# A change to a kernel

A Trainium2 kernel in raw Bass. Each change is traced through the code before it is run; then its result is given, and at the end why.

## The inputs

From the reference program:

~~~python
kernel_name = 'mk_prb_d2_jaxref_r8_37a456'
~~~

The reference program's inputs, by name, type and shape:

~~~text
L0_attn_x: float32 [32, 256, 128]
L0_attn_Wq: float32 [128, 128]
L0_attn_Wk: float32 [128, 128]
L0_attn_Wv: float32 [128, 128]
L0_attn_Wo: float32 [128, 128]
L0_ffn_gate_w: float32 [12, 128]
L0_ffn_expert_bias: float32 [12]
L0_ffn_w1: float32 [8, 256, 128]
L0_ffn_w2: float32 [8, 128, 256]
L1_attn_Wq: float32 [4, 128, 128]
L1_attn_Wk: float32 [4, 128, 128]
L1_attn_Wv: float32 [4, 128, 128]
L1_attn_Wg: float32 [4, 128, 128]
L1_attn_Wo: float32 [4, 128, 128]
L1_attn_W1: float32 [4, 128, 256]
L1_attn_W2: float32 [4, 256, 128]
L1_attn_ln_scale: float32 [128]
L1_attn_ln_bias: float32 [128]
L1_attn_gn_scale: float32 [4, 128]
L1_attn_gn_bias: float32 [4, 128]
L1_ffn_gate_w: float32 [8, 128]
L1_ffn_w_up: float32 [8, 384, 128]
L1_ffn_w_down: float32 [8, 128, 192]
L1_ffn_sg_gate: float32 [192, 128]
L1_ffn_sg_up: float32 [192, 128]
L1_ffn_sg_down: float32 [128, 192]
~~~

## The kernel

This version passes the check below. Parts that the changes do not touch are left out, as marked.

~~~python
from contextlib import ExitStack
import numpy as np
import concourse.bass as bass
from concourse import mybir
P = 128
F32 = mybir.dt.float32
F32R = mybir.dt.float32r
BF16 = mybir.dt.bfloat16
I32 = mybir.dt.int32
U32 = mybir.dt.uint32
ALU = mybir.AluOpType
ACT = mybir.ActivationFunctionType
AX = mybir.AxisListType
T = 256
NB = 2
TOK = NB * T
NT = TOK // P
D = 128
H0, DH0 = 16, 8
H1, DH1, L1 = 8, 16, 4
HG, HR = 4, 32
RM, RS = 24, 26
SPLITS = [("k", 0), ("k", 1), ("q", 0), ("q", 1), ("k", 2), ("k", 3), ("q", 2), ("q", 3)]
SPLIT_BANK = [0, 2, 1, 3] * 2
E0, EALL0 = 8, 12
E1 = 8
BLK = 384
EPS = 1e-5
BIG = -1e30
EARLY = 5
HEAD_LAYER = 1
HEAD_STEPS = 9
BODY_STEPS = 57
class Sig:
    def __init__(self, sem, per_pass):
        self.sem, self.per_pass = sem, per_pass
    def at(self, it, n):
        return it * self.per_pass + n
def shape_constants():
    def bf16_bits(t):
        return (t.view(np.uint32) >> 16).astype(np.uint16)
# ... lines 42 to 51 left out
    def factors(high, low, scale=1.0):
        hi, lo = np.isin(row, high), np.isin(row, low)
        return (np.stack([hi * 1.0 - lo, lo * 1.0], 1) * scale).astype(f)
# ... lines 55 to 78 left out
    c["iota"] = np.tile(np.arange(16, dtype=f)[None, None], (P, NT, 1)).reshape(P, NT * 16)
# ... lines 80 to 89 left out
def program(nc, x, out, w):
    passes = x.shape[0] // TOK
    with ExitStack() as ctx:
        def sb(name, shape, dt=F32):
            return ctx.enter_context(nc.sbuf_tensor(name, shape, dt))
        sigs = {}
        def sig(name, per_pass):
            sigs[name] = Sig(ctx.enter_context(nc.semaphore(name)), per_pass)
            return sigs[name]
        W = {n: sb("s_" + n, list(a.shape), a.dtype) for n, a in w.items()}
# ... lines 100 to 124 left out
        Kg = sb("Kg", [P, 2, TOK])
        with nc.sbuf_tensor("Kr", [P, H0, TOK], F32R) as Kr:
# ... lines 127 to 129 left out
        mx = sb("mx", [P, NB, 2, H0, 1])
        NPR = 8
        Pr = sb("Pr", [P, NPR, BLK])
        Osb = sb("Osb", [P, 4, TOK])
        On = sb("On", [P, 4, TOK])
        rc = sb("rc", [P, T])
        th = sb("th", [P, 2, TOK])
        hf = sb("hf", [P, 4, TOK])
        x1 = sb("x1", [P, NT, D])
        X = sb("X", [P, NT, D])
# ... lines 140 to 145 left out
        Z = Osb[:, 2:4]
# ... lines 147 to 150 left out
        bank = [ctx.enter_context(nc.psum_tensor(f"bank{i}", [P, 512], F32)) for i in range(8)]
        weights_in = ctx.enter_context(nc.semaphore("weights_in"))
        set_up = ctx.enter_context(nc.semaphore("set_up"))
        fold_ps = ctx.enter_context(nc.semaphore("fold_ps"))
# ... lines 155 to 171 left out
        NLN = NB * (1 + 2 * L1)
# ... lines 173 to 180 left out
        gap_ready = sig("gap_ready", 1)
        tanh_ready = sig("tanh_ready", 1)
        kq0_ps = sig("kq0_ps", len(SPLITS))
        high_ready = sig("high_ready", len(SPLITS))
        split_ready = sig("split_ready", len(SPLITS))
        v_ps = sig("v_ps", 1)
        k_ready = sig("k_ready", H0)
        v_ready = sig("v_ready", 1)
        NP1 = 12
        rows_ps = sig("rows_ps", NB * NP1)
        rows_max = sig("rows_max", NB * NP1)
        maxT_ps = sig("maxT_ps", NB)
        max_wide = sig("max_wide", NB)
        max_high = sig("max_high", 2 * NB)
        max_split = sig("max_split", 2 * NB)
        q_shifted = sig("q_shifted", 2 * NB)
        cols_ps = sig("cols_ps", NB * H0)
        exp_ready = sig("exp_ready", NB * H0)
        NG = NB * H0 // 4
# ... lines 200 to 208 left out
        hid_ready = sig("hid_ready", 2 * E0)
# ... lines 210 to 218 left out
        LB = L1 * NB
# ... lines 220 to 229 left out
        KD, KA = 5, 3
# ... lines 231 to 244 left out
        z_weighed = sig("z_weighed", LB)
        z_ready = sig("z_ready", LB)
        wo_ps = sig("wo_ps", LB)
        ffh_ps = sig("ffh_ps", LB)
        gelu_ready = sig("gelu_ready", LB)
        w2_ps = sig("w2_ps", LB)
        mx_wide = Pr[:, 0:3].rearrange("p n c -> p (n c)")[:, 0:2 * H0 * HR]
        pieces = []
        def couple(a, c):
            return [("gate", a, c), ("up", a, c + 1)]
        base = 3 * (E1 // 2)
        for pair in range(E1 // 2):
            if pair == 0:
# ... lines 258 to 270 left out
        def slot(l, s):
            i = sum(len(layer) for layer in plan[:l]) + s
            last = l == L1 - 1 and s == len(plan[l]) - 1
            return pieces[starts[i]:len(pieces) if last else starts[i + 1]]
        def down_blocks(e):
            pair, odd = (e // 2, e % 2)
            a = 3 * pair + odd
            b = 3 * pair + 2 if e < E1 else base + 1
            return [(a, 2 * e), (b, 2 * e + 1)]
        A_bank = [bank[0], bank[2]]
        B_bank = [bank[1], bank[3]]
        late = []
        for e in range(EARLY, E0 - 1):
            late += [("up", e, 0), ("up", e, 1), ("down", e, 0), ("down", e, 1)]
        late = late[:3] + [late[4], late[3], late[5]] + late[6:] if len(late) > 4 else late
        late_at = [-1, -1, 2, 4, 7, 12, 15, 18]
        def late_pieces(n):
            return [piece for piece, at in zip(late, late_at) if at == n]
        def item(n):
            b, i = n // NP1, n % NP1
            g, j = i // 3, i % 3
            return (b, 0, g, HG * g, HG) if j == 0 else (b, 1, g, HG * g + 2 * (j - 1), 2)
        def half(b):
            return slice(b * T, (b + 1) * T)
        def tiles(b):
            return range(2 * b, 2 * b + 2)
        def pair_view(t):
            return t[:, 0:TOK].rearrange("p (q t) -> p q t", q=2)
# ... lines 299 to 303 left out
            def load(p):
                sp.dma_start(x_in[:], x[bass.ds(p * TOK, TOK), :].rearrange("(k p) c -> p k c", p=P)).then_inc(x_loaded.sem, 16)
            def store(p):
                sp.wait_ge(out_ready.sem, out_ready.at(p, 1))
                sp.dma_start(out[bass.ds(p * TOK, TOK), :].rearrange("(k p) c -> p k c", p=P), X[:]).then_inc(stored.sem, 16)
                sp.wait_ge(stored.sem, stored.at(p, 16))
                sp.sem_inc(out_free.sem, 1)
# ... lines 311 to 318 left out
        def _(pe):
            mm = nc.tensor.matmul
            pe.wait_ge(weights_in, 16 * len(w))
            for l in range(L1):
                mm(bank[l][:, 0:P], W["wvT1"][:, l * P:(l + 1) * P], W["centre"][:, :], start=True, stop=True).then_inc(fold_ps, 1)
            pe.wait_ge(set_up, 3)
            def transposes(dst, col, src, tiles):
                for j, k in enumerate(tiles):
                    last = nc.tensor.transpose(dst[:, col + j * P:col + (j + 1) * P], src[:, k, :], W["ident"][:, :])
                return last
            def by_token(dst, lhs, rhs_blocks, tiles, col=0):
                for i, k in enumerate(tiles):
                    n = len(rhs_blocks)
                    for j in range(n):
                        last = mm(dst[:, col + i * P:col + (i + 1) * P], lhs[j][:, k * P:(k + 1) * P], rhs_blocks[j],
                                  start=(j == 0), stop=(j == n - 1))
                return last
            def four_heads(dst, col, values, probs, first, second):
                for r in range(4):
                    mm(dst[32 * r:32 * r + 32, col:col + T], values[r][0], probs[r][:, first:first + T], start=True, stop=False, skip_group_check=True)
                for r in range(4):
                    last = mm(dst[32 * r:32 * r + 32, col + P:col + T], values[r][1], probs[r][:, second:second + P], start=False, stop=True,
                              skip_group_check=True)
                return last
            def up0(p, e, m):
                if e:
                    pe.wait_ge(hid_ready.sem, hid_ready.at(p, 2 * e + m - 1))
                c = (2 * e + m) * P
                mm(bank[4 + m][:, :], W["w1"][:, c:c + P], xnT0[:, :], start=True, stop=True).then_inc(up_ps.sem, 1)
            def down0(p, e, b):
                pe.wait_ge(hid_ready.sem, hid_ready.at(p, 2 * e + 2))
                if e or b:
                    pe.wait_ge(down_added.sem, down_added.at(p, NB * e + b))
                else:
                    pe.wait_ge(logits0_read.sem, logits0_read.at(p, 1))
                by_token(bank[6], [hf[:, 2 * (e % 2) + m] for m in range(2)],
                         [W["w2"][:, (2 * e + m) * P:(2 * e + m + 1) * P] for m in range(2)], tiles(b), b * T).then_inc(down_ps.sem, 1)
# ... lines 356 to 389 left out
                    up0(nxt, a, c)
                else:
                    down0(nxt, a, c)
            def project0(p, parts):
                for j in parts:
                    kind, g = SPLITS[j]
                    if j >= 4:
                        pe.wait_ge(split_ready.sem, split_ready.at(p, j - 3))
                    dst = bank[SPLIT_BANK[j]]
                    if kind == "k":
                        for b in range(NB):
                            mm(dst[:, half(b)], W["pos_rows"][:, :].bitcast(BF16), W["pos"][:, :].bitcast(BF16), start=(b == 0), stop=False,
                               skip_group_check=True)
                    mm(dst[:, :], W["w" + kind][:, g * P:(g + 1) * P], xnT0[:, :], start=(kind == "q"), stop=True,
                       skip_group_check=True).then_inc(kq0_ps.sem, 1)
                if 7 in parts:
                    by_token(bank[7], [xnT0], [W["wv"][:, :]], range(NT)).then_inc(v_ps.sem, 1)
            def first_block(it):
                def run_late(n):
                    for kind, e, c in late_pieces(n):
                        (up0 if kind == "up" else down0)(it, e, c)
                run_late(-1)
                for n in range(NB * NP1):
                    b, t_tile, g, h, cnt = item(n)
                    if n < NP1:
                        pe.wait_ge(k_ready.sem, k_ready.at(it, h + cnt))
                        pe.wait_ge(split_ready.sem, split_ready.at(it, 5 if n == 0 else 7 if g < 3 else 8))
                    if n >= 3:
                        pe.wait_ge(rows_max.sem, rows_max.at(it, n - 2))
                    dst = bank[n % 3][:, :].rearrange("p (h s) -> p h s", h=cnt)
                    width = P * (1 + t_tile)
                    mm(dst, Qg[:, g, b * T + t_tile * P:b * T + (t_tile + 1) * P],
                       Kr[:, h:h + cnt, b * T:b * T + width], start=True, stop=False, skip_group_check=True)
                    mm(dst[:, :, width - P:width], ident_bf, W["mask_q"][:, 0:cnt * P].bitcast(BF16).rearrange("p (h s) -> p h s", h=cnt),
                       start=False, stop=True, skip_group_check=True).then_inc(rows_ps.sem, 1)
                    run_late(n)
                    if n % NP1 == NP1 - 1:
                        pe.wait_ge(max_wide.sem, max_wide.at(it, b + 1))
                        if b == 0:
                            pe.wait_ge(v_ready.sem, v_ready.at(it, 1))
                        else:
                            pe.wait_ge(max_split.sem, max_split.at(it, 2 * b))
                        for g in range(4):
                            for k in range(2):
                                c = (2 * (g % 2) + k) * P
                                last = nc.tensor.transpose(bank[3 if g < 2 else 7][:, c:c + P],
                                                           mx_wide[:, (4 * k + g) * P:(4 * k + g + 1) * P], W["ident"][:, :])
                        last.then_inc(maxT_ps.sem, 1)
                def weigh(G):
                    b, q = G // 4, G % 4
                    pe.wait_ge(exp_ready.sem, exp_ready.at(it, 4 * G + 4))
                    if G == 0:
                        pe.wait_ge(max_split.sem, max_split.at(it, 2 * NB))
                    if b and q % 2 == 0:
                        pe.wait_ge(pv_copied.sem, pv_copied.at(it, 1 + q // 2))
                    heads = range(4 * q, 4 * q + 4)
                    four_heads(bank[3 if q < 2 else 7], (q % 2) * T,
                               [(Vx[:, 2 * b, h, :], Vx[:, 2 * b + 1, h, :]) for h in heads],
                               [Pr[:, h % NPR] for h in heads], P, 0).then_inc(pv_ps.sem, 1)
                def sum_rows(b, dst):
                    pe.wait_ge(pv_copied.sem, pv_copied.at(it, 2 * b + 2))
                    for q in range(4):
                        last = mm(dst[32 * q:32 * q + 32, 0:T], W["sum_rows"][:, :], Osb[:, q, half(b)], start=True, stop=True)
                    last.then_inc(sums_ps.sem, 1)
                def spread(b, banks):
                    pe.wait_ge(sums_inv.sem, sums_inv.at(it, b + 1))
                    for q in range(4):
                        last = mm(banks[q // 2][:, (q % 2) * T:(q % 2 + 1) * T], W["spread"][:, q * P:(q + 1) * P], rc[:, :], start=True, stop=True)
                        if q % 2:
                            last.then_inc(spread_ps.sem, 1)
                def project(b, dst):
                    pe.wait_ge(o_ready.sem, o_ready.at(it, 2 * b + 2))
                    by_token(dst, [On[:, q] for q in range(4)], [W["wo"][:, q * P:(q + 1) * P] for q in range(4)],
                             tiles(b)).then_inc(y0_ps.sem, 1)
                for G in range(NG):
                    for h in range(4 * (G % 4), 4 * (G % 4) + 4):
                        b = G // 4
                        n = b * H0 + h
                        dst = bank[n % 3]
                        if n >= 3:
                            pe.wait_ge(exp_ready.sem, exp_ready.at(it, n - 2))
                        if n % H0 == 0:
                            pe.wait_ge(q_shifted.sem, q_shifted.at(it, 2 * b + 2))
                        for j in range(2):
                            k0 = b * T + (1 - j) * P
                            mm(dst[:, j * T:(j + 1) * T], Kr[:, h, k0:k0 + P], Qg[:, h // HG, half(b)],
                               start=(j == 0), stop=False, skip_group_check=True)
                        mm(dst[:, P:P + T], ident_bf, W["mask_k"][:, :].bitcast(BF16), start=False, stop=True,
                           skip_group_check=True).then_inc(cols_ps.sem, 1)
                    if G:
                        weigh(G - 1)
                    if G == 1:
                        run_late(NB * NP1)
                    if G == 5:
                        sum_rows(0, bank[4])
                    if G == 6:
                        pe.wait_ge(down_added.sem, down_added.at(it, NB * (E0 - 1)))
                        spread(0, [bank[5], bank[6]])
                    if G == 7:
# ... lines 489 to 498 left out
            def second_block(it, nxt):
                def turn_input(b):
                    pe.wait_ge(xn_ready.sem, xn_ready.at(it, b + 1))
                    transposes(bank[7 - b], 0, xn, tiles(b)).then_inc(xnT_ps.sem, 1)
                def fill(l, s):
                    for piece in slot(l, s):
                        run(piece, it, nxt)
                turn_input(0)
                for l in range(L1):
                    def turn(which, b, dst):
                        n = (2 * l + which) * NB + b + 1
                        pe.wait_ge(ln_ready.sem, ln_ready.at(it, n))
                        transposes(dst, 0, xh, tiles(b)).then_inc(lnT_ps.sem, 1)
# ... lines 512 to 525 left out
                    def gates(b):
                        m = NB * l + b
                        pe.wait_ge(q1_rot.sem, q1_rot.at(it, m + 1))
                        for q in range(2):
                            last = mm(A_bank[b][:, q * T:(q + 1) * T], W["wg1"][:, (2 * l + q) * P:(2 * l + q + 1) * P], hT[:, half(b)], start=True, stop=True)
                        last.then_inc(g_ps.sem, 1)
# ... lines 532 to 544 left out
                    def retain(b, q):
                        m = NB * l + b
                        pe.wait_ge(att_ready.sem, att_ready.at(it, m * H1 + 4 * q + 4))
                        heads = range(4 * q, 4 * q + 4)
                        four_heads(A_bank[b], q * T, [(Vr[:, 2 * b, h, :], Vr[:, 2 * b + 1, h, :]) for h in heads],
                                   [Pr[:, h] for h in heads], 0, T).then_inc(ret_ps.sem, 1)
                    def variances(b):
                        m = NB * l + b
                        pe.wait_ge(ret_copied.sem, ret_copied.at(it, m + 1))
                        for k in range(2):
                            for q in range(2):
                                c = (2 * k + q) * 4
                                last = mm(B_bank[b][:, c:c + 4], sq[:, q, (2 * b + k) * P:(2 * b + k + 1) * P], W["mean_sq"][:, :], start=True, stop=True)
                        last.then_inc(var_ps.sem, 1)
                    def spread_roots(b):
                        m = NB * l + b
                        pe.wait_ge(roots_wide.sem, roots_wide.at(it, m + 1))
                        for q in range(2):
                            for k in range(2):
                                last = nc.tensor.transpose(B_bank[b][:, (2 * q + k) * P:(2 * q + k + 1) * P],
                                                           rsx[:, b, (2 * k + q) * 4:(2 * k + q) * 4 + 4, :].rearrange("p r c -> p (r c)"),
                                                           W["ident"][:, :])
                        last.then_inc(rootsT_ps.sem, 1)
                    def out_project(b):
                        m = NB * l + b
                        pe.wait_ge(z_ready.sem, z_ready.at(it, m + 1))
                        by_token(A_bank[b], [Z[:, q] for q in range(2)],
                                 [W["wo1"][:, (2 * l + q) * P:(2 * l + q + 1) * P] for q in range(2)], tiles(b)).then_inc(wo_ps.sem, 1)
                    def hidden(b):
                        pe.wait_ge(lnT_ready.sem, lnT_ready.at(it, (2 * l + 1) * NB + b + 1))
                        for j in range(2):
                            last = mm(A_bank[b][:, j * T:(j + 1) * T], W["w11"][:, (2 * l + j) * P:(2 * l + j + 1) * P], hT[:, half(b)], start=True, stop=True)
                        last.then_inc(ffh_ps.sem, 1)
                    def last_product(b):
                        pe.wait_ge(gelu_ready.sem, gelu_ready.at(it, NB * l + b + 1))
                        by_token(B_bank[b], [Hh[:, j] for j in range(2)],
                                 [W["w21"][:, (2 * l + j) * P:(2 * l + j + 1) * P] for j in range(2)], tiles(b)).then_inc(w2_ps.sem, 1)
# ... lines 582 to 645 left out
        def _(act):
            A = nc.scalar.activation
            act.wait_ge(weights_in, 16 * len(w))
            act.wait_ge(fold_ps, L1)
            for l in range(L1):
                last = A(wv_c[:, l * P:(l + 1) * P], bank[l][:, 0:P], ACT.Copy)
            last.then_inc(set_up, 1)
            def silu0(p, e, m):
                act.wait_ge(up_ps.sem, up_ps.at(p, 2 * e + m + 1))
                A(hf[:, 2 * (e % 2) + m], bank[4 + m][:, :], ACT.Silu).then_inc(hid_ready.sem, 1)
            def run(piece, p, nxt):
                kind, a, c = piece
                if kind == "gate":
                    act.wait_ge(gate1_ps.sem, gate1_ps.at(p, a + 1))
                    if a >= 2:
                        act.wait_ge(hid1_ready.sem, hid1_ready.at(p, a - 1))
                    A(th[:, a % 2], bank[4][:, :], ACT.Silu).then_inc(silu1_ready.sem, 1)
                elif nxt is None:
                    return
                elif kind == "turn0":
                    act.wait_ge(xnT0_ps.sem, xnT0_ps.at(nxt, 1))
                    A(xnT0[:, :], bank[6][:, :], ACT.Copy).then_inc(xnT0_ready.sem, 1)
                elif kind == "up0":
                    silu0(nxt, a, c)
                    if a == 0 and c == 1:
                        act.wait_ge(gap0_ready.sem, gap0_ready.at(nxt, 1))
                        A(gth[:, :], gd[:, :], ACT.Tanh, scale=0.5).then_inc(tanh0_ready.sem, 1)
            def first_block(it):
                for j in range(len(SPLITS)):
                    kind, g = SPLITS[j]
                    act.wait_ge(kq0_ps.sem, kq0_ps.at(it, j + 1))
                    if j >= 2:
                        act.wait_ge(split_ready.sem, split_ready.at(it, j - 1))
                    bias = W["bias_q"][:, g:g + 1] if kind == "q" else W["bias_k"][:, 0:1]
                    A(th[:, j % 2].bitcast(F32R), bank[SPLIT_BANK[j]][:, :], ACT.Identity, bias=bias,
                      scale=W["split_" + kind][:, 0:1]).then_inc(high_ready.sem, 1)
                act.wait_ge(v_ps.sem, v_ps.at(it, 1))
                A(Vx[:, :, :, 0:DH0], bank[7][:, :].rearrange("p (k h d) -> p k h d", k=NT, h=H0), ACT.Copy).then_inc(v_ready.sem, 1)
                def silu_late(parts):
                    for n in parts:
                        for kind, e, c in late_pieces(n):
                            if kind == "up":
                                silu0(it, e, c)
                def max_highs(b):
                    act.wait_ge(maxT_ps.sem, maxT_ps.at(it, b + 1))
                    for j in range(2):
                        if b == 0:
                            act.wait_ge(split_ready.sem, split_ready.at(it, 7 + j))
                        else:
                            act.wait_ge(q_shifted.sem, q_shifted.at(it, j + 1))
                        A(th[:, j].bitcast(F32R), bank[3 + 4 * j][:, :], ACT.Copy, scale=W["split_m"][:, 0:1]).then_inc(max_high.sem, 1)
                silu_late(range(-1, NP1))
                max_highs(0)
                silu_late(range(NP1, NB * NP1))
                max_highs(1)
                def copy_o(i):
                    act.wait_ge(pv_ps.sem, pv_ps.at(it, 2 * i + 2))
                    b, q = i // 2, 2 * (i % 2)
                    A(Osb[:, q:q + 2, half(b)], pair_view(bank[3 if q == 0 else 7]), ACT.Copy).then_inc(pv_copied.sem, 1)
                for G in range(NG):
                    for n in range(4 * G, 4 * G + 4):
                        act.wait_ge(cols_ps.sem, cols_ps.at(it, n + 1))
                        if n % 4 == 0 and n >= NPR:
                            act.wait_ge(pv_ps.sem, pv_ps.at(it, G - 1))
                        A(Pr[:, n % NPR], bank[n % 3][:, P:P + BLK], ACT.Exp).then_inc(exp_ready.sem, 1)
                    if G in (2, 4, 6):
                        copy_o(G // 2 - 1)
                copy_o(3)
                for m in range(2):
                    silu0(it, E0 - 1, m)
            def second_block(it, nxt):
                def turned_input(b):
                    act.wait_ge(xnT_ps.sem, xnT_ps.at(it, b + 1))
                    A(xnT[:, half(b)], bank[7 - b][:, 0:T], ACT.Copy).then_inc(xnT_ready.sem, 1)
                def fill(l, s):
                    for piece in slot(l, s):
                        run(piece, it, nxt)
                turned_input(0)
                for l in range(L1):
                    def turned(which, b, src):
                        act.wait_ge(lnT_ps.sem, lnT_ps.at(it, (2 * l + which) * NB + b + 1))
                        A(hT[:, half(b)], src[:, 0:T], ACT.Identity, bias=W["ln_b"][:, 0:1], scale=W["ln_s"][:, 0:1]).then_inc(lnT_ready.sem, 1)
                    def values(b):
                        act.wait_ge(v1_ps.sem, v1_ps.at(it, NB * l + b + 1))
                        A(Vr[:, 2 * b:2 * b + 2, :, 0:DH1], bank[7][:, 0:T].rearrange("p (k h d) -> p k h d", k=2, h=H1), ACT.Copy).then_inc(v1_ready.sem, 1)
                    def mask_keys(b):
                        act.wait_ge(k1_sum.sem, k1_sum.at(it, NB * l + b + 1))
                        for h in range(KD, H1):
                            A(Km[:, h, half(b)], Kh[:, half(b)], ACT.Copy, scale=W["head_mask"][:, h:h + 1]).then_inc(k1_act.sem, 1)
                    def gates(b):
                        act.wait_ge(g_ps.sem, g_ps.at(it, NB * l + b + 1))
                        A(Gs[:, :, half(b)], pair_view(A_bank[b]), ACT.Silu).then_inc(g_ready.sem, 1)
                    def scale_gates(b):
                        m = NB * l + b
                        act.wait_ge(g_ready.sem, g_ready.at(it, m + 1))
                        act.wait_ge(q1_ready.sem, q1_ready.at(it, m + 1))
                        act.wait_ge(k1_sum.sem, k1_sum.at(it, m + 1))
                        for j, name in enumerate(("gn_s", "gn_b")):
                            for q in range(2):
                                c = 2 * l + q
                                last = A(qr[:, b, j, q * T:(q + 1) * T], Gs[:, q, half(b)], ACT.Copy, scale=W[name][:, c:c + 1])
                        last.then_inc(g_scaled.sem, 1)
                    def retained(b):
                        act.wait_ge(ret_ps.sem, ret_ps.at(it, 2 * (NB * l + b) + 2))
                        A(sq[:, :, half(b)], pair_view(A_bank[b]), ACT.Square)
                        A(Osb[:, 0:2, half(b)], pair_view(A_bank[b]), ACT.Copy).then_inc(ret_copied.sem, 1)
                    def gelu(b):
                        act.wait_ge(ffh_ps.sem, ffh_ps.at(it, NB * l + b + 1))
                        A(Hh[:, :, half(b)], pair_view(A_bank[b]), ACT.Gelu_apprx_tanh).then_inc(gelu_ready.sem, 1)
                    turned(0, 0, A_bank[0])
# ... lines 756 to 770 left out
                    if l == 0:
                        act.wait_ge(gap_ready.sem, gap_ready.at(it, 1))
                        A(gth[:, :], gd[:, :], ACT.Tanh, scale=0.5).then_inc(tanh_ready.sem, 1)
                    fill(l, 4)
                    retained(0)
# ... lines 776 to 795 left out
        def _(pool):
            G = nc.gpsimd
# ... lines 798 to 800 left out
            G.memset(Vx[:, :, :, DH0:DH0 + 1], 1.0).then_inc(set_up, 1)
            pool.wait_ge(weights_in, 16 * len(w))
            def head_roots(p):
                for b in range(NB):
                    k = slice(2 * b, 2 * b + 2)
                    pool.wait_ge(stats0.sem, stats0.at(p, b + 1))
                    G.tensor_tensor(ln_v0[:, k, 0], mv0[:, k, 1], W["eps"][:, 0:2], ALU.add).then_inc(eps0.sem, 1)
                    pool.wait_ge(eps0.sem, eps0.at(p, b + 1))
                    G.tensor_tensor(ln_r0[:, k, 0], ln_v0[:, k, 0], W["minus_half"][:, 0:2], ALU.pow).then_inc(root0.sem, 1)
            def roots(it, n, b):
                k = slice(2 * b, 2 * b + 2)
                pool.wait_ge(ln_stats.sem, ln_stats.at(it, n + 1))
                G.tensor_tensor(ln_v[:, k, 0], mv[:, k, 1], W["eps"][:, 0:2], ALU.add).then_inc(ln_eps.sem, 1)
                pool.wait_ge(ln_eps.sem, ln_eps.at(it, n + 1))
                G.tensor_tensor(ln_r[:, k, 0], ln_v[:, k, 0], W["minus_half"][:, 0:2], ALU.pow).then_inc(ln_root.sem, 1)
            def one_pass(it, nxt):
                for b in range(NB):
                    for j in range(2):
                        pool.wait_ge(max_split.sem, max_split.at(it, 2 * b + j + 1))
                        q = Qg[:, 2 * j:2 * j + 2, half(b)]
                        G.tensor_tensor(q, q, pair_view(th[:, j]).bitcast(F32R), ALU.add).then_inc(q_shifted.sem, 1)
# ... lines 822 to 842 left out
        def _(dve):
            V = nc.vector
# ... lines 845 to 847 left out
            def head_link(p, ins):
                steps[0] += 1
                ins.then_inc(head_step.sem, 1)
                dve.wait_ge(head_step.sem, head_step.at(p, steps[0]))
            def body_link(p, ins):
                steps[1] += 1
                ins.then_inc(body_step.sem, 1)
                dve.wait_ge(body_step.sem, body_step.at(p, steps[1]))
            def settle():
                V.memset(settled[:, :], 0.0)
            def statistics(link, p, b, src, st, mv):
                for k in tiles(b):
                    last = V.bn_stats(st[:, k], src[:, k])
                link(p, last)
                settle()
                for k in tiles(b):
                    last = V.bn_aggr(mv[:, k], st[:, k])
                return last
            def scaled(b, src, dst, mv, ln_r):
                for k in tiles(b):
                    last = V.tensor_scalar(dst[:, k], src[:, k], mv[:, k, 0:1], ln_r[:, k], ALU.subtract, ALU.mult)
                return last
# ... lines 870 to 884 left out
            def weights_of_experts(link, p, n, dst):
                V.tensor_scalar(gw[:, 0], gth[:, :], 0.5, 0.5, ALU.mult, ALU.add)
                link(p, V.tensor_scalar(gw[:, 1], gth[:, :], -0.5, 0.5, ALU.mult, ALU.add))
                for j in range(2):
                    last = V.tensor_tensor(ge[:, j, :, 0:n], ge[:, j, :, 0:n], gw[:, j].unsqueeze(2).to_broadcast([P, NT, n]), ALU.mult)
                link(p, last)
                link(p, V.tensor_tensor(dst[:, :, 0:n], ge[:, 0, :, 0:n], ge[:, 1, :, 0:n], ALU.add))
            def logits_of(n):
                return bank[6][:, 0:NT * 16].rearrange("p (k e) -> p k e", k=NT)[:, :, 0:n]
            def add0(p, e, b, dst):
                dve.wait_ge(down_ps.sem, down_ps.at(p, NB * e + b + 1))
                if e:
                    dve.wait_ge(down_added.sem, down_added.at(p, NB * e + b - 1))
                for k in tiles(b):
                    last = V.scalar_tensor_tensor(dst[:, k], bank[6][:, k * P:(k + 1) * P], comb0[:, k, e:e + 1], acc[:, k], ALU.mult, ALU.add)
                last.then_inc(down_added.sem, 1)
            def head_statistics(p):
                dve.wait_ge(x_loaded.sem, x_loaded.at(p, 16))
                steps[0] = 0
                for b in range(NB):
                    statistics(head_link, p, b, x_in, st0, mv0).then_inc(stats0.sem, 1)
            def head_normalise(p):
                for b in range(NB):
                    dve.wait_ge(stats0.sem, stats0.at(p, b + 1))
                    dve.wait_ge(root0.sem, root0.at(p, b + 1))
                    last = scaled(b, x_in, xn0, mv0, ln_r0)
                last.then_inc(xn0_ready.sem, 1)
            def run(piece, p, nxt):
                kind, a, c = piece
                if kind == "up":
                    dve.wait_ge(silu1_ready.sem, silu1_ready.at(p, a + 1))
                    dve.wait_ge(up1_ps.sem, up1_ps.at(p, a + 1))
                    V.tensor_tensor(hf[:, a % 4], th[:, a % 2], bank[5][:, :], ALU.mult).then_inc(hid1_ready.sem, 1)
                elif kind == "down":
                    dve.wait_ge(down1_ps.sem, down1_ps.at(p, NB * a + c + 1))
# ... lines 920 to 943 left out
            def by_half(t, b):
                return t[:, 2 * b:2 * b + 2].rearrange("p k c -> p (k c)")
            def stats(it, n, b, src):
                statistics(body_link, it, b, src, st, mv).then_inc(ln_stats.sem, 1)
            def normalise(it, n, b, src, dst, ready):
                dve.wait_ge(ln_stats.sem, ln_stats.at(it, n + 1))
                dve.wait_ge(ln_root.sem, ln_root.at(it, n + 1))
                scaled(b, src, dst, mv, ln_r).then_inc(ready.sem, 1)
            def first_block(it):
                steps[1] = 0
                for j in range(len(SPLITS)):
                    kind, g = SPLITS[j]
                    dst = Kg[:, g % 2].bitcast(F32R) if kind == "k" else Qg[:, g]
                    dve.wait_ge(high_ready.sem, high_ready.at(it, j + 1))
                    V.scalar_tensor_tensor(dst, bank[SPLIT_BANK[j]][:, :], W["split_" + kind][:, 1:2],
                                           th[:, j % 2].bitcast(F32R), ALU.mult, ALU.add).then_inc(split_ready.sem, 1)
                    if kind == "k":
                        dve.wait_ge(split_ready.sem, split_ready.at(it, j + 1))
                        for h in range(g * HG, (g + 1) * HG):
                            V.tensor_scalar(Kr[:, h], dst, W["head_mask0"][:, h % HG:h % HG + 1], None,
                                            ALU.mult).then_inc(k_ready.sem, 1)
                def add_late(n):
                    for kind, e, c in late_pieces(n):
                        if kind == "down":
                            add0(it, e, c, acc)
                def split_max(b):
                    for j in range(2):
                        dve.wait_ge(max_high.sem, max_high.at(it, 2 * b + j + 1))
                        V.scalar_tensor_tensor(th[:, j].bitcast(F32R), bank[3 + 4 * j][:, :], W["split_m"][:, 1:2],
                                               th[:, j].bitcast(F32R), ALU.mult, ALU.add).then_inc(max_split.sem, 1)
                add_late(-1)
                for n in range(NB * NP1):
                    b, k, g, h, cnt = item(n)
                    dve.wait_ge(rows_ps.sem, rows_ps.at(it, n + 1))
                    V.tensor_reduce(mx[:, b, k, h:h + cnt], bank[n % 3][:, :].rearrange("p (h s) -> p h s", h=cnt),
                                    AX.X, ALU.max).then_inc(rows_max.sem, 1)
                    if n % NP1 == NP1 - 1:
                        dve.wait_ge(rows_max.sem, rows_max.at(it, n + 1))
                        if b:
                            dve.wait_ge(maxT_ps.sem, maxT_ps.at(it, b))
                        V.tensor_copy(mx_wide.rearrange("p (h r) -> p h r", r=HR), mx[:, b].rearrange("p k h r -> p (k h) r").to_broadcast([P, 2 * H0, HR])).then_inc(max_wide.sem, 1)
                    if n:
                        add_late(n - 1)
                    if n == NP1 + 2:
                        split_max(0)
                add_late(NB * NP1 - 1)
                split_max(1)
                add_late(NB * NP1)
                def invert_sums(b, src):
                    dve.wait_ge(sums_ps.sem, sums_ps.at(it, b + 1))
                    V.reciprocal(rc[:, :], src[:, 0:T]).then_inc(sums_inv.sem, 1)
                def divide(b, banks):
                    for j in range(2):
                        dve.wait_ge(spread_ps.sem, spread_ps.at(it, 2 * b + j + 1))
                        V.tensor_tensor(On[:, 2 * j:2 * j + 2, half(b)], Osb[:, 2 * j:2 * j + 2, half(b)], pair_view(banks[j]), ALU.mult).then_inc(o_ready.sem, 1)
                invert_sums(0, bank[4])
                divide(0, [bank[5], bank[6]])
                dve.wait_ge(y0_ps.sem, y0_ps.at(it, 1))
                dve.wait_ge(down_added.sem, down_added.at(it, NB * (E0 - 1)))
                V.tensor_tensor(by_half(acc, 0), by_half(acc, 0), bank[4][:, 0:T], ALU.add).then_inc(y0_added.sem, 1)
                invert_sums(1, bank[0])
                dve.wait_ge(y0_added.sem, y0_added.at(it, 1))
                add0(it, E0 - 1, 0, x1)
                dve.wait_ge(down_added.sem, down_added.at(it, NB * E0 - 1))
                stats(it, 0, 0, x1)
                divide(1, [bank[1], bank[2]])
# ... lines 1010 to 1014 left out
                dve.wait_ge(y0_ps.sem, y0_ps.at(it, 2))
                dve.wait_ge(down_added.sem, down_added.at(it, NB * E0))
                body_link(it, V.tensor_tensor(by_half(x1, 1), by_half(acc, 1), bank[3][:, 0:T], ALU.add))
                stats(it, 2, 1, x1)
# ... lines 1019 to 1022 left out
            def second_block(it, nxt):
                def fill(l, s):
                    for piece in slot(l, s):
                        run(piece, it, nxt)
                for l in range(L1):
                    def rotate(b):
                        m = NB * l + b
                        dve.wait_ge(kk_ps.sem, kk_ps.at(it, m + 1))
                        body_link(it, V.tensor_tensor(qr[:, b, 1], B_bank[b][:, :], W["rope"][:, 2 * T:4 * T], ALU.mult))
                        V.tensor_tensor(Kh[:, half(b)], qr[:, b, 1, 0:T], qr[:, b, 1, T:2 * T], ALU.add).then_inc(k1_sum.sem, 1)
                        dve.wait_ge(qq_ps.sem, qq_ps.at(it, m + 1))
                        V.tensor_tensor(qr[:, b, 0], A_bank[b][:, :], W["rope"][:, 0:2 * T], ALU.mult).then_inc(q1_rot.sem, 1)
                        dve.wait_ge(k1_sum.sem, k1_sum.at(it, m + 1))
                        for h in range(KD):
                            V.tensor_scalar(Km[:, h, half(b)], Kh[:, half(b)], W["head_mask"][:, h:h + 1], None, ALU.mult).then_inc(k1_dve.sem, 1)
                    def causal(b, heads):
                        for h in heads:
                            n = (NB * l + b) * H1 + h
                            dve.wait_ge(att_ps.sem, att_ps.at(it, n + 1))
                            if b and h % 4 == 0:
                                dve.wait_ge(ret_ps.sem, ret_ps.at(it, 2 * NB * l + h // 4 + 1))
                            src = B_bank[b] if h % 2 == 0 else bank[7]
                            V.tensor_tensor(Pr[:, h], src[:, 0:BLK], W["causal"][:, :], ALU.mult).then_inc(att_ready.sem, 1)
                    def read_variances(b):
                        m = NB * l + b
                        dve.wait_ge(var_ps.sem, var_ps.at(it, m + 1))
                        V.tensor_scalar(rv[:, b], B_bank[b][:, 0:16], EPS, None, ALU.add).then_inc(var_read.sem, 1)
                    def widen_roots(b):
                        m = NB * l + b
                        dve.wait_ge(var_root.sem, var_root.at(it, m + 1))
                        V.tensor_copy(rsx[:, b], rr[:, b].unsqueeze(2).to_broadcast([P, 16, 32])).then_inc(roots_wide.sem, 1)
                    def weigh_gates(b):
                        m = NB * l + b
                        dve.wait_ge(g_scaled.sem, g_scaled.at(it, m + 1))
                        dve.wait_ge(ret_copied.sem, ret_copied.at(it, m + 1))
                        V.tensor_tensor(Z[:, :, half(b)], Osb[:, 0:2, half(b)], pair_view(qr[:, b, 0]), ALU.mult).then_inc(z_weighed.sem, 1)
                    def group_norm(b):
                        m = NB * l + b
                        dve.wait_ge(z_weighed.sem, z_weighed.at(it, m + 1))
                        dve.wait_ge(rootsT_ps.sem, rootsT_ps.at(it, m + 1))
                        body_link(it, V.tensor_tensor(Z[:, :, half(b)], Z[:, :, half(b)], pair_view(B_bank[b]), ALU.mult))
                        V.tensor_tensor(Z[:, :, half(b)], Z[:, :, half(b)], pair_view(qr[:, b, 1]), ALU.add).then_inc(z_ready.sem, 1)
                    def add_retention(b):
                        dve.wait_ge(wo_ps.sem, wo_ps.at(it, NB * l + b + 1))
                        body_link(it, V.tensor_tensor(by_half(Yr, b), by_half(xn if l == 0 else X, b), A_bank[b][:, 0:T], ALU.add))
                        stats(it, NB * (2 + 2 * l) + b, b, Yr)
                    def add_ffn(b):
                        if l == 0 and b == 0:
                            dve.wait_ge(out_free.sem, out_free.at(it, 1))
                        dve.wait_ge(w2_ps.sem, w2_ps.at(it, NB * l + b + 1))
                        body_link(it, V.tensor_tensor(by_half(X, b), by_half(Yr, b), B_bank[b][:, 0:T], ALU.add))
                        if l + 1 < L1:
                            stats(it, NB * (3 + 2 * l) + b, b, X)
# ... lines 1076 to 1141 left out
    def z(*s):
        return np.zeros(s, f)
# ... lines 1144 to 1178 left out
    up, half = a["L1_ffn_w_up"], 192
# ... lines 1180 to 1197 left out
def kernel(**inputs):
# ... lines 1199 to 1205 left out
    w = {n: nc.dram_tensor("w_" + n, v.shape, mybir.dt.from_np(v.dtype), kind="ExternalInput").ap() for n, v in arrays.items()}
    x = np.ascontiguousarray(a["L0_attn_x"].reshape(-1, D))
    x_dram = nc.dram_tensor("x", x.shape, F32, kind="ExternalInput").ap()
    out = nc.dram_tensor("out", x.shape, F32, kind="ExternalOutput").ap()
# ... lines 1210 to 1215 left out
~~~

## The check

Each version is built for the chip and then run in the instruction-level simulator with its race detector on. The run must end, and the outputs must be finite and agree with the reference within bounds. A version can fail by a data race, a semaphore race, a deadlock, NaN or inf, wrong values, a read of memory that it has not written, or a refusal by the build. The simulator fills memory that was never written with NaN and refuses most reads of bytes that still belong to an earlier tile. The race detector takes semaphore waits and drains, with what follows from them, as order. Queue order serves between TensorE's matmuls and transposes, except in the row-tile case below; on another engine it does not order a compute instruction's write after an earlier compute instruction's read, whatever the distance. It also counts as data races, when nothing orders them, two engines on one PSUM bank and 32-partition quadrant, reads included; two matmuls from different row tiles of one tiling mode into one bank and quadrant; and two Pool instructions in which different Q7 cores both read or both write the same 16 partitions, the cores being counted from each operand's start partition. A wait on an engine's compute instruction covers its earlier compute instructions. Most reads of SBUF or PSUM bytes last written under another tensor's name are refused, padding included.

## Change 1, to the kernel above

~~~diff
--- before.py
+++ after.py
@@ -184,7 +184,8 @@
         high_ready = sig("high_ready", len(SPLITS))
         split_ready = sig("split_ready", len(SPLITS))
         v_ps = sig("v_ps", 1)
-        k_ready = sig("k_ready", H0)
+        k_ready = sig("k_ready", H0 - 4)
+        k_ready_act = sig("k_ready_act", 4)
         v_ready = sig("v_ready", 1)
         NP1 = 12
         rows_ps = sig("rows_ps", NB * NP1)
@@ -248,7 +249,8 @@
         ffh_ps = sig("ffh_ps", LB)
         gelu_ready = sig("gelu_ready", LB)
         w2_ps = sig("w2_ps", LB)
-        mx_wide = Pr[:, 0:3].rearrange("p n c -> p (n c)")[:, 0:2 * H0 * HR]
+        mx_wide = [On[:, 2 * b:2 * b + 2].rearrange("p n c -> p (n c)") for b in range(NB)]
+        MAX_BANK = [(3, 7), (4, 5)]
         pieces = []
         def couple(a, c):
             return [("gate", a, c), ("up", a, c + 1)]
@@ -283,7 +285,7 @@
         for e in range(EARLY, E0 - 1):
             late += [("up", e, 0), ("up", e, 1), ("down", e, 0), ("down", e, 1)]
         late = late[:3] + [late[4], late[3], late[5]] + late[6:] if len(late) > 4 else late
-        late_at = [-1, -1, 2, 4, 7, 12, 15, 18]
+        late_at = [-2, -2, -1, 2, 5, 10, 14, 18]
         def late_pieces(n):
             return [piece for piece, at in zip(late, late_at) if at == n]
         def item(n):
@@ -393,6 +395,9 @@
             def project0(p, parts):
                 for j in parts:
                     kind, g = SPLITS[j]
+                    if j == 4:
+                        for what, e, c in late_pieces(-2):
+                            up0(p, e, c)
                     if j >= 4:
                         pe.wait_ge(split_ready.sem, split_ready.at(p, j - 3))
                     dst = bank[SPLIT_BANK[j]]
@@ -408,11 +413,25 @@
                 def run_late(n):
                     for kind, e, c in late_pieces(n):
                         (up0 if kind == "up" else down0)(it, e, c)
+                def turn_maxima(b):
+                    pe.wait_ge(max_wide.sem, max_wide.at(it, b + 1))
+                    if b == 0:
+                        pe.wait_ge(v_ready.sem, v_ready.at(it, 1))
+                        pe.wait_ge(split_ready.sem, split_ready.at(it, len(SPLITS)))
+                    else:
+                        pe.wait_ge(hid_ready.sem, hid_ready.at(it, 2 * (E0 - 1)))
+                    for g in range(4):
+                        for k in range(2):
+                            c = (2 * (g % 2) + k) * P
+                            last = nc.tensor.transpose(bank[MAX_BANK[b][g // 2]][:, c:c + P],
+                                                       mx_wide[b][:, (4 * k + g) * P:(4 * k + g + 1) * P], W["ident"][:, :])
+                    last.then_inc(maxT_ps.sem, 1)
                 run_late(-1)
                 for n in range(NB * NP1):
                     b, t_tile, g, h, cnt = item(n)
                     if n < NP1:
-                        pe.wait_ge(k_ready.sem, k_ready.at(it, h + cnt))
+                        pe.wait_ge(k_ready.sem, k_ready.at(it, (HG - 1) * (g + 1)))
+                        pe.wait_ge(k_ready_act.sem, k_ready_act.at(it, g + 1))
                         pe.wait_ge(split_ready.sem, split_ready.at(it, 5 if n == 0 else 7 if g < 3 else 8))
                     if n >= 3:
                         pe.wait_ge(rows_max.sem, rows_max.at(it, n - 2))
@@ -423,23 +442,13 @@
                     mm(dst[:, :, width - P:width], ident_bf, W["mask_q"][:, 0:cnt * P].bitcast(BF16).rearrange("p (h s) -> p h s", h=cnt),
                        start=False, stop=True, skip_group_check=True).then_inc(rows_ps.sem, 1)
                     run_late(n)
-                    if n % NP1 == NP1 - 1:
-                        pe.wait_ge(max_wide.sem, max_wide.at(it, b + 1))
-                        if b == 0:
-                            pe.wait_ge(v_ready.sem, v_ready.at(it, 1))
-                        else:
-                            pe.wait_ge(max_split.sem, max_split.at(it, 2 * b))
-                        for g in range(4):
-                            for k in range(2):
-                                c = (2 * (g % 2) + k) * P
-                                last = nc.tensor.transpose(bank[3 if g < 2 else 7][:, c:c + P],
-                                                           mx_wide[:, (4 * k + g) * P:(4 * k + g + 1) * P], W["ident"][:, :])
-                        last.then_inc(maxT_ps.sem, 1)
+                    if n == NP1 + 1:
+                        turn_maxima(0)
                 def weigh(G):
                     b, q = G // 4, G % 4
                     pe.wait_ge(exp_ready.sem, exp_ready.at(it, 4 * G + 4))
                     if G == 0:
-                        pe.wait_ge(max_split.sem, max_split.at(it, 2 * NB))
+                        pe.wait_ge(max_split.sem, max_split.at(it, 2))
                     if b and q % 2 == 0:
                         pe.wait_ge(pv_copied.sem, pv_copied.at(it, 1 + q // 2))
                     heads = range(4 * q, 4 * q + 4)
@@ -476,7 +485,9 @@
                                start=(j == 0), stop=False, skip_group_check=True)
                         mm(dst[:, P:P + T], ident_bf, W["mask_k"][:, :].bitcast(BF16), start=False, stop=True,
                            skip_group_check=True).then_inc(cols_ps.sem, 1)
-                    if G:
+                    if G == 0:
+                        turn_maxima(1)
+                    else:
                         weigh(G - 1)
                     if G == 1:
                         run_late(NB * NP1)
@@ -671,21 +682,28 @@
                         act.wait_ge(gap0_ready.sem, gap0_ready.at(nxt, 1))
                         A(gth[:, :], gd[:, :], ACT.Tanh, scale=0.5).then_inc(tanh0_ready.sem, 1)
             def first_block(it):
+                def silu_late(parts):
+                    for n in parts:
+                        for kind, e, c in late_pieces(n):
+                            if kind == "up":
+                                silu0(it, e, c)
                 for j in range(len(SPLITS)):
                     kind, g = SPLITS[j]
+                    if j == 4:
+                        silu_late([-2])
                     act.wait_ge(kq0_ps.sem, kq0_ps.at(it, j + 1))
                     if j >= 2:
                         act.wait_ge(split_ready.sem, split_ready.at(it, j - 1))
                     bias = W["bias_q"][:, g:g + 1] if kind == "q" else W["bias_k"][:, 0:1]
                     A(th[:, j % 2].bitcast(F32R), bank[SPLIT_BANK[j]][:, :], ACT.Identity, bias=bias,
                       scale=W["split_" + kind][:, 0:1]).then_inc(high_ready.sem, 1)
+                    if j in (2, 3, 6, 7):
+                        act.wait_ge(split_ready.sem, split_ready.at(it, j - 1))
+                        g = SPLITS[j - 2][1]
+                        A(Kr[:, HG * g + HG - 1], Kg[:, g % 2].bitcast(F32R), ACT.Copy,
+                          scale=W["head_mask0"][:, HG - 1:HG]).then_inc(k_ready_act.sem, 1)
                 act.wait_ge(v_ps.sem, v_ps.at(it, 1))
                 A(Vx[:, :, :, 0:DH0], bank[7][:, :].rearrange("p (k h d) -> p k h d", k=NT, h=H0), ACT.Copy).then_inc(v_ready.sem, 1)
-                def silu_late(parts):
-                    for n in parts:
-                        for kind, e, c in late_pieces(n):
-                            if kind == "up":
-                                silu0(it, e, c)
                 def max_highs(b):
                     act.wait_ge(maxT_ps.sem, maxT_ps.at(it, b + 1))
                     for j in range(2):
@@ -693,11 +711,10 @@
                             act.wait_ge(split_ready.sem, split_ready.at(it, 7 + j))
                         else:
                             act.wait_ge(q_shifted.sem, q_shifted.at(it, j + 1))
-                        A(th[:, j].bitcast(F32R), bank[3 + 4 * j][:, :], ACT.Copy, scale=W["split_m"][:, 0:1]).then_inc(max_high.sem, 1)
-                silu_late(range(-1, NP1))
+                        A(th[:, j].bitcast(F32R), bank[MAX_BANK[b][j]][:, :], ACT.Copy, scale=W["split_m"][:, 0:1]).then_inc(max_high.sem, 1)
+                silu_late(range(-1, NP1 + 1 + 1))
                 max_highs(0)
-                silu_late(range(NP1, NB * NP1))
-                max_highs(1)
+                silu_late(range(NP1 + 1 + 1, NB * NP1))
                 def copy_o(i):
                     act.wait_ge(pv_ps.sem, pv_ps.at(it, 2 * i + 2))
                     b, q = i // 2, 2 * (i % 2)
@@ -708,6 +725,8 @@
                         if n % 4 == 0 and n >= NPR:
                             act.wait_ge(pv_ps.sem, pv_ps.at(it, G - 1))
                         A(Pr[:, n % NPR], bank[n % 3][:, P:P + BLK], ACT.Exp).then_inc(exp_ready.sem, 1)
+                    if G == 0:
+                        max_highs(1)
                     if G in (2, 4, 6):
                         copy_o(G // 2 - 1)
                 copy_o(3)
@@ -955,11 +974,13 @@
                     kind, g = SPLITS[j]
                     dst = Kg[:, g % 2].bitcast(F32R) if kind == "k" else Qg[:, g]
                     dve.wait_ge(high_ready.sem, high_ready.at(it, j + 1))
+                    if kind == "k" and g >= 2:
+                        dve.wait_ge(k_ready_act.sem, k_ready_act.at(it, g - 1))
                     V.scalar_tensor_tensor(dst, bank[SPLIT_BANK[j]][:, :], W["split_" + kind][:, 1:2],
                                            th[:, j % 2].bitcast(F32R), ALU.mult, ALU.add).then_inc(split_ready.sem, 1)
                     if kind == "k":
                         dve.wait_ge(split_ready.sem, split_ready.at(it, j + 1))
-                        for h in range(g * HG, (g + 1) * HG):
+                        for h in range(g * HG, (g + 1) * HG - 1):
                             V.tensor_scalar(Kr[:, h], dst, W["head_mask0"][:, h % HG:h % HG + 1], None,
                                             ALU.mult).then_inc(k_ready.sem, 1)
                 def add_late(n):
@@ -969,7 +990,7 @@
                 def split_max(b):
                     for j in range(2):
                         dve.wait_ge(max_high.sem, max_high.at(it, 2 * b + j + 1))
-                        V.scalar_tensor_tensor(th[:, j].bitcast(F32R), bank[3 + 4 * j][:, :], W["split_m"][:, 1:2],
+                        V.scalar_tensor_tensor(th[:, j].bitcast(F32R), bank[MAX_BANK[b][j]][:, :], W["split_m"][:, 1:2],
                                                th[:, j].bitcast(F32R), ALU.mult, ALU.add).then_inc(max_split.sem, 1)
                 add_late(-1)
                 for n in range(NB * NP1):
@@ -979,12 +1000,10 @@
                                     AX.X, ALU.max).then_inc(rows_max.sem, 1)
                     if n % NP1 == NP1 - 1:
                         dve.wait_ge(rows_max.sem, rows_max.at(it, n + 1))
-                        if b:
-                            dve.wait_ge(maxT_ps.sem, maxT_ps.at(it, b))
-                        V.tensor_copy(mx_wide.rearrange("p (h r) -> p h r", r=HR), mx[:, b].rearrange("p k h r -> p (k h) r").to_broadcast([P, 2 * H0, HR])).then_inc(max_wide.sem, 1)
+                        V.tensor_copy(mx_wide[b].rearrange("p (h r) -> p h r", r=HR), mx[:, b].rearrange("p k h r -> p (k h) r").to_broadcast([P, 2 * H0, HR])).then_inc(max_wide.sem, 1)
                     if n:
                         add_late(n - 1)
-                    if n == NP1 + 2:
+                    if n == NP1 + 1 + 3:
                         split_max(0)
                 add_late(NB * NP1 - 1)
                 split_max(1)
~~~

### Trace

1. Hunks, in order.
 - `k_ready` drops to 12 per pass; new `k_ready_act` has 4.
 - `mx_wide` moves from `Pr[:, 0:3]` to a list of two `On` views; `MAX_BANK = [(3, 7), (4, 5)]`.
 - `late_at` becomes -2,-2,-1,2,5,10,14,18.
 - `project0` issues the -2 pieces at j == 4.
 - PE gains `turn_maxima(b)`; the K waits become two semaphores.
 - The transpose block at the end of each half is removed; b = 0 is called at n == 13, and `weigh(0)` waits `max_split` 2.
 - `turn_maxima(1)` is called at G == 0, after that group's score columns.
 - ACT masks one head in four into `Kr`, runs the -2 silus early, and runs `max_highs(1)` after the G == 0 exps.
 - DVE waits `k_ready_act` before reusing `Kg`, masks three heads, reads `MAX_BANK`, drops a `maxT_ps` wait, and runs `split_max(0)` at n == 16.

2. K masking. ACT acts at j = 2, 3, 6, 7 for g = 0, 1, 2, 3. At j = 2 it waits `split_ready` 1 (k0 written); at j = 6 it waits 5 (k2 written). Does DVE overwrite `Kg[:, 0]` for k2 before ACT has read k0? `k_ready_act.at(it, g - 1)` with g = 2 is 1, which is ACT's k0 read. For g = 3 it is 2. PE waits 3(g+1) and g+1: 3 and 1 at g = 0, 12 and 4 at g = 3. The masked column `HG - 1` is head 3 of the group, and `range(g * HG, (g + 1) * HG - 1)` leaves exactly that one. ACT reads and writes SBUF with a per-partition scale, which is legal. The counts match.

3. `mx_wide`. `On[:, 2b:2b+2]` holds 2 × 512 = 1024 columns, and 2·H0·HR = 1024. DVE writes it under the name `On` and PE then reads it through `max_wide`. `divide(0)` later overwrites both views. Could that precede the second transposes? `divide` waits `spread_ps`, issued by PE after `turn_maxima(1)`, and a PE wait covers earlier PE instructions. The old `maxT_ps` wait guarded one shared buffer; two disjoint views replace it. Previous-pass readers of `On` are covered by DVE's `y0_ps.at(it, 2)` wait; any aliases lie in left-out lines and are not judged.

4. Late pieces. The order is up(5,0), up(5,1) at -2; down(5,0) at -1; up(6,0) at 2; down(5,1) at 5; up(6,1) at 10; down(6,0) at 14; down(6,1) at 18.
 - `down0(5,0)` needs `hid_ready` 12, supplied by the ACT silus at j == 4.
 - down(5,1) needs `down_added` 11, supplied by DVE's `add_late(-1)`.
 - down(6,0) needs 12, added by DVE in trip 6; down(6,1) needs 13, added in trip 15.
 - ACT's `range(-1, 14)` runs silus for 2 and 10 before `max_highs(0)`.
 The printed cycle of waits closes. The places where `project0` is called are left out.

5. Does the maxima handshake deadlock? PE at n = 13 waits `max_wide` 1 (DVE, n = 11), `v_ready` 1 and `split_ready` 8. ACT then runs `max_highs(0)`, and DVE at n = 16 runs `split_max(0)`. PE reaches rows 16 with only `rows_max` 14 needed. Pool raises `q_shifted` to 2. PE's column 0 waits for that 2. Column 3 waits `exp_ready` 1. ACT's four exps precede `max_highs(1)`, which waits `maxT_ps` 2, and PE issues that right after column 3. Nothing waits in a ring.

6. Banks 4 and 5 in `turn_maxima(1)`. `hid_ready` 14 means ACT has read both ups of expert 6. `sum_rows(0, bank[4])` at G == 5 follows column 16, which waits `q_shifted` 4; Pool raises that only after `max_split` 4, so DVE's reads of banks 4 and 5 are over. Bank 3 in `weigh(0)` waits `max_split` 2, which is the last DVE read of banks 3 and 7 for b = 0. These reuses are ordered.

7. The removed block also held waits. At n = 23 it ran `pe.wait_ge(max_wide.sem, max_wide.at(it, b + 1))`, value 2, before the G loop. DVE raises that after `rows_max` 24, so it covered every reduction. Now it sits inside `turn_maxima(1)`, reached only after columns 0 to 3. What protects banks 0, 1, 2 from those columns?
 - Rows 21, 22, 23 write banks 21 % 3 = 0, 1, 2, read by DVE's `tensor_reduce` of the same trips.
 - Row 23 waits `rows_max.at(it, n - 2)` = 21, covering reductions 0 to 20 only.
 - `run_late(23)` is empty, since the largest `late_at` is 18.
 - Column 0 writes `bank[n % 3]` = bank 0. Its only wait is `q_shifted.at(it, 2)`; the `exp_ready` wait needs n >= 3.

8. Might `q_shifted` 2 imply reduction 21? Pool raises it after `max_split` 2. DVE raises `max_split` 2 in `split_max(0)`, at n == NP1 + 1 + 3 = 16, straight after reduction 16. So that chain covers reductions up to 16, and row 23's wait extends PE's knowledge to 20. Reduction 21 is ordered with neither.

9. Consequence: PE's column 0 matmul, `start=True` on bank 0 columns 0:128, then 128:256 and the mask into 128:384, is unordered with DVE's read of all 512 columns of bank 0 for row 21. Columns 1 and 2 stand the same way to reductions 22 and 23 in banks 1 and 2. All quadrants are shared. The Trainium skill's PSUM page says that the hardware does not arbitrate a TensorE write against a VectorE read in one bank and quadrant, and asks for a semaphore by bank. The column matmul depends only on tokens of half 0, so no data dependence on the late maxima closes this either.

10. Remaining: Pool shifts `Qg` half 0 after `max_split` 1 and 2, hence after `maxT_ps` 1, which follows all rows of b = 0 on PE; half 1 follows `maxT_ps` 2, after row 23. `th` is rewritten for b = 1 only after `q_shifted` 1 and 2. Both are closed.

11. Weighing: no deadlock or illegal operand appears in the printed lines. The lost `max_wide` wait before column 0 leaves three PSUM banks with an unordered write after read in every pass; it is absent from the order itself, not from one timing. Wrong row maxima could follow from an overwrite, but the detector should meet the race first. The forecast is a data race on bank 0 between score column 0 and reduction 21.

Verdict before the run: it fails with a data race (chance of passing: 4 in 100).

### Result

The version failed with a data race.

~~~text
PsumBankConflict: PSUM bank conflict (core 0): PE WRITE(bank0) and the earlier DVE READ(bank0) both use PSUM bank 0, partitions 0-31, and nothing orders them: the earlier instruction is DVE instruction #112 and engine PE is only synchronized with DVE instructions through #111.
Prior Instruction I-5101 : DVE TensorReduce wait:S[rows_ps]>=R[DVE_tmp_5098] out=[dt.float32@mx_set+44:[[64, 128], [1, 4]]] in=[dt.float32@bank0_set:[[512, 128], [128, 4], [1, 128]]] op=AluOpType.max axis=AxisListType.X  update:S[rows_max]++1
Current Instruction I-499 :  PE Matmult wait:S[q_shifted]>=R[PE_tmp_312] out=[dt.float32@bank0_set:[[512, 128], [1, 256]]] in=[dt.float32r@Qg_set:[[2048, 128], [1, 256]], dt.float32r@Kr_set+128:[[8192, 128], [1, 128]]] start_tensor_calc=True stop_tensor_calc=False tile_size=(128, 128) tile_position=(0, 0) 
~~~

## Trying a fix

Steps 7 to 9 found this fault: the PE write is score column 0, and the DVE `TensorReduce` I-5101 is bank 0's last row reduction. Columns 0, 1 and 2 must wait for `rows_max` 22, 23 and 24, covering all three banks.

~~~diff
--- before.py
+++ after.py
@@ -478,4 +478,6 @@
                         if n >= 3:
                             pe.wait_ge(exp_ready.sem, exp_ready.at(it, n - 2))
+                        else:
+                            pe.wait_ge(rows_max.sem, rows_max.at(it, NB * NP1 - 2 + n))
                         if n % H0 == 0:
                             pe.wait_ge(q_shifted.sem, q_shifted.at(it, 2 * b + 2))
~~~

NB * NP1 - 2 + n gives 22, 23, 24 for columns 0, 1, 2, exactly the reductions that last read banks 0, 1 and 2. Rows 21 to 23 are already issued and DVE needs nothing from the columns to reach them, so no ring arises. The second maxima turn stays behind column 3. Left-out aliases of `On`, or the left-out calls of `project0`, might still hide a second fault; the printed chains otherwise close. Chance of passing: 86 in 100.

The patched version passed the check.

The run confirms that the three waits close the race and that no deadlock or second fault shows; the patched version was not run on a chip. The patch cures the fault: each wait covers exactly the last reduction of its bank. Each of columns 0 to 2 may no longer overlap the last reduction of its own bank, but column 0 may still run beside reductions 22 and 23, which read banks 1 and 2. `turn_maxima(1)` stays behind column 3, so no part of the change is given up.

## Why change 1 failed

Before the change, the wait for `max_wide` 2 in row trip n = 23 stood before column 0. DVE raises that count only after waiting for `rows_max` 24, so it also protected all three banks.

The rule is on the Trainium skill's PSUM page: a TensorE write and a VectorE read in one bank and quadrant need a semaphore.

On a chip. Hardware does not arbitrate, so an overlap can raise `PSUM_COLLISION` and give the read wrong data (not run).

The trace in hindsight. The forecast was right, by the reported cause. Steps 7 and 8 decided it, and both hold.

Step 9 is false in "columns 0:128, then 128:256": `dst[:, j * T:(j + 1) * T]` with T = 256 gives 0:256, then 256:512, and the message shows `[1, 256]`. The mask range 128:384 is right.

Steps 3 and 4 leave `On` aliases and `project0` calls to left-out lines; the patched version's pass settles them for the checker.

To carry over. When a block holding a semaphore wait is moved later on TensorE, list what that wait also ordered for the instructions now ahead of it, and recount for each PSUM bank they reuse whether the remaining waits reach its last access by VectorE or ScalarE.
